# A change to a kernel

A Trainium2 kernel in raw Bass. Each change is traced through the code before it is run; then its result is given, and at the end why.

## The inputs

The reference program's inputs, by name, type and shape:

~~~text
L0_attn_x: float32 [1, 4096, 256]
L0_attn_Wq: float32 [256, 256]
L0_attn_bq: float32 [256]
L0_attn_Wk: float32 [2, 256, 256]
L0_attn_bk: float32 [2, 256]
L0_attn_Wv: float32 [2, 256, 256]
L0_attn_bv: float32 [2, 256]
L0_attn_Wo: float32 [256, 256]
L0_attn_bo: float32 [256]
L0_attn_ln_g: float32 [256]
L0_attn_ln_b: float32 [256]
L0_ffn_gate_w: float32 [256, 8]
L0_ffn_bias: float32 [8]
L0_ffn_up_w: float32 [8, 256, 1024]
L0_ffn_up_b: float32 [8, 1024]
L0_ffn_down_w: float32 [8, 1024, 256]
L0_ffn_down_b: float32 [8, 256]
L0_ffn_sw_up: float32 [256, 1024]
L0_ffn_sb_up: float32 [1024]
L0_ffn_sw_down: float32 [1024, 256]
L0_ffn_sb_down: float32 [256]
L0_c: float32 [1, 256]
L0_wmod: float32 [256, 1536]
~~~

## The kernel

This version passes the check below. Parts that the changes do not touch are left out, as marked.

~~~python
# ... lines 1 to 3 stand in the diff
ALU = mybir.AluOpType
ACT = mybir.ActivationFunctionType
F32 = mybir.dt.float32
F32R = mybir.dt.float32r
BF16 = mybir.dt.bfloat16
U32 = mybir.dt.uint32
I32 = mybir.dt.int32
AX = mybir.AxisListType
P = 128
N, C = 4096, 256
NT = N // P
TG = 4
NG = NT // TG
CK = C // P
HEADS, D = 16, 16
KV = 2
E, TOPK = 8, 2
INNER = 4 * C
MK = INNER // P
TR = 2 * P
REG = N + TR
# ... lines 25 to 31 left out
EPS_LN, EPS = 1e-5, 1e-6
HALF = 512
SRAW = 229312 - 2 * CK * INNER * 4
class Map:
    def __init__(self, nc, start):
        self.nc, self.at = nc, start
# ... lines 38 to 45 left out
def adaln_block(nc, x, Wq, bq, Wk, bk, Wv, bv, Wo, bo, ln_g, ln_b, gate_w, gate_b, up_w, up_b,
# ... lines 47 to 49 left out
    sem = lambda name: ctx.enter_context(nc.semaphore(name))
# ... lines 51 to 57 left out
    def wait(eng, semaphore, value):
        eng.wait_ge(semaphore, value)
        if not isinstance(value, int):
            eng.sem_inc(waited, 1)
# ... lines 62 to 77 stand in the diff
    one_f = keep("one_f", [P, P], F32)
    x_at = keep.at
    X = keep("X", [P, NT, C], F32)
    mv1 = keep("mv1", [P, NT, 2], F32)
    rs1 = keep("rs1", [P, 4, NT], F32)
    gate_a = keep("gate_a", [P, C], F32)
    scale_b = keep("scale_b", [P, C], F32)
    shift_b = keep("shift_b", [P, C], F32)
    gate_fb = keep("gate_fb", [P, C], F32)
    bo_row = keep("bo_row", [P, C], F32)
    sbd_row = keep("sbd_row", [P, C], F32)
    idt = keep("idt", [P, NT], U32)
# ... lines 90 to 96 stand in the diff
    etab = keep("etab", [P, ETL], I32)
    ktab = keep("ktab", [P, ETL], I32)
    stab = keep("stab", [P, ETL], I32)
    rtab = keep("rtab", [P, ETL], I32)
    ntab = keep("ntab", [P, ETL], I32)
    vtab = keep("vtab", [P, ETL - FULL], I32)
    ubias = keep("ubias", [P, E * MK], F32)
    phase = keep.at
    att = Map(nc, phase)
    su = att("su", [P, 2, CK, INNER], F32R)
# ... lines 107 to 114 stand in the diff
    bq_col = att("bq_col", [P, CK], F32)
    tri = att("tri", [P, P], BF16)
    one_b = att("one_b", [P, P], BF16)
    q_at = att.at
# ... lines 119 to 150 left out
    gw_raw = b1("gw_raw", [P, CK, E], F32)
# ... lines 152 to 159 left out
    sq_a = Map(nc, SRAW)("sq_a", [P, TG, CK, HALF], F32)
    b2 = Map(nc, after_q)
    q5 = b2("q5", [P, CK, HALF], F32)
    sq_c = b2("sq_c", [P, CK, HALF], F32)
    nq = b2("nq", [P, 2, NG * TG * HEADS], F32)
    square_of = lambda g: (sq_a[:, 3], sq_a[:, 2], ksq[:], sq_c[:], sq_a[:, 0], sq_a[:, 1], sq_a[:, 2], sq_a[:, 3])[g]
    DONE = 3
    NQ = TG * HEADS
# ... lines 168 to 176 left out
    c_col = b1("c_col", [P, CK], F32)
    c_act = b1("c_act", [P, CK], F32)
    s_col = b1("s_col", [P, CK], F32)
# ... lines 180 to 186 stand in the diff
    x_in = [sem(f"x_in{g}") for g in range(5)]
    x_of = (0, 1, 2, 3, 3, 4, 4, 4)
    (consts, c_silu, c_spread, mod_mm, mod_ok, wt_mm, wa_ok, w_hi1, w_lo1, kb_mm, kb_ok, qb_mm, qb_ok, pool0,
# ... lines 190 to 201 left out
    later = lambda g, n: not isinstance(g, int) or g >= n
# ... lines 203 to 207 left out
    with ExitStack() as mem, nc.Block(no_gpsimd_drain=True) as block:
# ... lines 209 to 212 left out
        def _(sp):
# ... lines 214 to 217 left out
            sp.dma_start(X[:, 0:TG], x_v[:, 0:TG]).then_inc(x_in[0], 16)
            sp.dma_start(bk_row[:], bk.rearrange("k c -> (k c)").partition_broadcast(P)).then_inc(ld_b, 16)
            sp.dma_start(bq_col[:], bq.rearrange("(k p) -> p k", p=P)).then_inc(ld_b, 16)
            for g in (1, 2):
                sp.dma_start(X[:, TG * g:TG * g + TG], x_v[:, TG * g:TG * g + TG]).then_inc(x_in[x_of[g]], 16)
# ... lines 223 to 225 left out
            for g in (3, 4):
                sp.dma_start(X[:, TG * g:TG * g + TG], x_v[:, TG * g:TG * g + TG]).then_inc(x_in[x_of[g]], 16)
# ... lines 228 to 234 stand in the diff
                (gw_raw[:], gate_w.rearrange("(k p) e -> p k e", p=P)),
                (ub_raw[:], up_b.rearrange("e (m p) -> (e m) p", p=P)),
            ):
                sp.dma_start(dst, src).then_inc(ld_row, 16)
            for g in range(5, NG):
                sp.dma_start(X[:, TG * g:TG * g + TG], x_v[:, TG * g:TG * g + TG]).then_inc(x_in[x_of[g]], 16)
# ... lines 241 to 246 left out
        def _(pool):
            step = [0]
            def link(ins):
                step[0] += 1
                ins.then_inc(pool0, 1)
                pool.wait_ge(pool0, step[0])
# ... lines 253 to 263 left out
            for k in range(CK):
                ins = nc.gpsimd.affine_select(out=eye2[:, k], in_=eye2[:, k], compare_op=ALU.not_equal, fill=1.0,
                                              base=P * k, pattern=[[-1, C]], channel_multiplier=1)
            link(ins)
            nc.gpsimd.memset(expo[:, 0], 0.5)
            nc.gpsimd.memset(expo[:, 1], -0.5).then_inc(consts, 1)
# ... lines 270 to 276 stand in the diff
                                         base=0, pattern=[[-D, P // D]], channel_multiplier=1))
            link(nc.gpsimd.affine_select(out=heads[:], in_=heads[:], compare_op=ALU.is_ge, fill=0.0,
                                         base=D - 1, pattern=[[D, P // D]], channel_multiplier=-1))
            bl = blocks[:].rearrange("p (h d) -> p h d", d=D)
            link(nc.gpsimd.affine_select(out=bl, in_=one_f[:].rearrange("p (h d) -> p h d", d=D),
                                         compare_op=ALU.is_ge, fill=0.0,
                                         base=0, pattern=[[-D, P // D], [0, D]], channel_multiplier=1))
            link(nc.gpsimd.affine_select(out=bl, in_=bl, compare_op=ALU.is_ge, fill=0.0,
                                         base=D - 1, pattern=[[D, P // D], [0, D]], channel_multiplier=-1))
            link(nc.gpsimd.iota(idt[:], [[1, NT]], base=0, channel_multiplier=NT))
            link(nc.gpsimd.iota(idb[:, :, 0:1], [[1, NT], [0, 1]], base=BIG, channel_multiplier=NT,
                                allow_small_or_imprecise_dtypes=True))
            link(nc.gpsimd.iota(idb[:, :, 1:2], [[2, NT], [0, 1]], base=1, channel_multiplier=2 * NT,
                                allow_small_or_imprecise_dtypes=True))
            link(nc.gpsimd.iota(iota_e[:], [[1, E]], base=0, channel_multiplier=0,
                                allow_small_or_imprecise_dtypes=True))
            link(nc.gpsimd.iota(reg_e[:], [[REG, E]], base=0, channel_multiplier=0,
# ... lines 294 to 301 stand in the diff
                nc.gpsimd.tensor_tensor(wA[:, 3 + i], wA[:, 3 + i], eye2[:], ALU.add).then_inc(v_eye, 1)
            rstd(2)
# ... lines 304 to 327 left out
            def split(n):
# ... lines 329 to 335 left out
                nc.gpsimd.tensor_tensor(w[:, 1], src, f32(w[:, 0]), ALU.subtract).then_inc(sw_lo, 1)
# ... lines 337 to 345 left out
        def _(act):
# ... lines 347 to 451 left out
            nc.scalar.activation(q5[:], qT[:, :, 0:HALF], ACT.Identity, bias=expo[:, 0, 0:1]).then_inc(q_pre, 1)
# ... lines 453 to 464 left out
        def _(pe):
# ... lines 466 to 557 left out
            def output():
                pe.wait_ge(row_cp, 1)
                weight(5, 0).then_inc(wo_mm, 1)
                pe.wait_ge(ld_row, 16 * N_ROW)
                pe.wait_ge(v_raw, 2)
                nc.tensor.transpose(psG[:, 2, 0:E * MK], ub_raw[:], ident[0:E * MK, 0:E * MK]).then_inc(ub_mm, 1)
# ... lines 564 to 645 left out
        def _(dve):
            def statistics(g):
                dve.wait_ge(x_in[x_of[g]], 16 * x_of.count(x_of[g]))
                for n in range(TG * g, TG * g + TG):
                    nc.vector.bn_stats(bn0[:, n], X[:, n]).then_inc(x_stat, 1)
# ... lines 651 to 667 left out
            nc.vector.tensor_copy(c_rows[:], c_act[:].unsqueeze(2).broadcast_to([P, CK, P])).then_inc(c_spread, 1)
# ... lines 669 to 674 left out
            nc.vector.tensor_copy(sa_rows[:], psG[:, 0, 0:CK].unsqueeze(2).broadcast_to([P, CK, P])).then_inc(mod_ok, 1)
# ... lines 676 to 699 left out
            def body(g, more):
# ... lines 701 to 705 left out
                def reduce(t):
                    dve.wait_ge(k_sq, TG * g + t + 1)
                    nc.vector.tensor_reduce(kss[:, t], ksq[:, t % 2].rearrange("p (h d) -> p h d", d=D),
                                            AX.X, ALU.add).then_inc(k_red, 1)
                n = [0]
                def link(ins):
                    n[0] += 1
                    ins.then_inc(k_inv, 1)
                    dve.wait_ge(k_inv, INVERSE * g + n[0])
# ... lines 715 to 718 left out
                if not g:
# ... lines 720 to 724 left out
                    dve.wait_ge(ld_row, 16 * N_ROW)
# ... lines 726 to 773 left out
            def chain(ins):
# ... lines 775 to 778 left out
            nc.vector.tensor_copy(nq[:, 0, 0:NQ], psT[:, 1, 0:NQ]).then_inc(nm_ev, 1)
# ... lines 780 to 803 left out
            nc.vector.tensor_copy(nq[:, 0, NQ:DONE * NQ], psT[:, 1, NQ:DONE * NQ]).then_inc(nm_ev, 1)
    oz = b2("oz", [P, TG, C], F32)
    bn2 = b2("bn2", [P, 2, TG, 6], F32)
    mv2 = b2("mv2", [P, 2, TG, 2], F32)
# ... lines 808 to 814 stand in the diff
    ghi = b2("ghi", [P, 3, HALF], F32R)
    glo = b2("glo", [P, 3, HALF], F32R)
# ... lines 817 to 837 stand in the diff
    ntl = b2("ntl", [P, E], F32)
    used = b2("used", [P, E], F32)
# ... lines 840 to 848 left out
    tcmp = gej[:].rearrange("p j e -> p (j e)")[:, 0:E * NT // 2].rearrange("p (e t) -> p e t", e=E)
    tabf = b2("tabf", [P, 4, ETL], F32)
    pari = b2("pari", [P, ETL], I32)
    cap = b2("cap", [P, E], F32)
# ... lines 853 to 876 left out
    def load_rows(sp, row, u):
        sp.dma_start(hin[:, u], hs[bass.ds(row, TR), 0:C].rearrange("(h p) c -> p h c", p=P)).then_inc(h_in[u], 16)
    def load_tails(sp, row, u):
        sp.dma_start(meta[:, u], hs[bass.ds(row, TR), C:ROW].rearrange("(h p) c -> p h c", p=P)).then_inc(m_in[u], 16)
    up_v = up_w.rearrange("e (k p) n -> e p k n", p=P)
    down_v = down_w.rearrange("e (k p) n -> e p k n", p=P)
    def weights(sp, e):
        sp.dma_start(raw_up[:], up_v[bass.ds(e, 1)].rearrange("a p k n -> p (a k) n")).then_inc(up_in, 16)
        sp.dma_start(raw_dn[:], down_v[bass.ds(e, 1)].rearrange("a p k n -> p (a k) n")).then_inc(dn_in, 16)
    def split_hi(act, n, s, which=(0, 1), halves=(0, 1)):
# ... lines 887 to 893 left out
    def split_lo(dve, n, s, which=(0, 1), halves=(0, 1)):
        for i in which:
            src = (raw_up, raw_dn)[i][:].rearrange("p k n -> p (k n)")
            hi, lo = [(wup, wdn)[i][s][:, a].rearrange("p k n -> p (k n)") for a in range(2)]
            for h in halves:
                at = slice(h * W // 2, (h + 1) * W // 2)
                dve.wait_ge(w_hi, 4 * n + 2 * i + h + 1)
                ins = nc.vector.tensor_tensor(lo[:, at], src[:, at], f32(hi[:, at]), ALU.subtract)
            if halves[-1] == 1:
# ... lines 903 to 912 stand in the diff
        body(1, 1, True, True)
        body(2, 0, True, True)
# ... lines 915 to 919 left out
    PASSES = ((0, 0), (0, 1), (1, 0))
    psY = ctx.enter_context(nc.psum_tensor("psY", [P, 2, HALF], F32))
    with ExitStack() as mem, nc.Block(no_gpsimd_drain=True) as block:
        psU = mem.enter_context(nc.psum_tensor("psU", [P, 2, HALF], F32))
# ... lines 924 to 930 stand in the diff
        def _(pe):
            def body(g, q, att_on, ffn_on):
                f, r = g - 1, 1 - q
                first = isinstance(g, int) and g == 0
# ... lines 935 to 950 left out
                def outs(h):
                    if not h:
                        pe.wait_ge(q_pre, g + 1)
                    if later(g, 1):
                        pe.wait_ge(th_lo, 2 * g) if h else pe.wait_ge(x_ev, 2 * g - 1)
# ... lines 956 to 961 left out
                def turn_z(k):
                    pe.wait_ge(zo_ok, TG * g + TG)
                    if later(g, 1):
                        pe.wait_ge(th_lo, 2 * g - 1 + k)
# ... lines 966 to 968 left out
                def attend(h):
                    if not h:
                        pe.wait_ge(o_ev, 2 * g + 1)
                        pe.wait_ge(tz_lo, 2 * g + 2)
# ... lines 973 to 980 left out
                    mm.then_inc(a_mm, 1)
                def turn_h(k):
                    pe.wait_ge(h2_ok, TG * g + TG)
                    pe.wait_ge(x_ev, 2 * g + 2)
                    for t in range(TG):
                        mm = nc.tensor.transpose(psZ[:, k, t * P:(t + 1) * P], h2[:, q, t, k * P:(k + 1) * P], ident[:])
                    mm.then_inc(th_mm, 1)
                def gate():
                    pe.wait_ge(th_lo, 2 * f + 2)
                    if later(f, 1):
                        pe.wait_ge(u_g, MK * f)
                    else:
# ... lines 993 to 1001 stand in the diff
                    wait(pe, gt_cp, f + 1)
# ... lines 1003 to 1010 stand in the diff
                    nc.tensor.matmul(psM[:, RANK:RANK + TG * E], tri[:], ohb[:].rearrange("p t e -> p (t e)"),
                                     start=True, stop=False, skip_group_check=True)
# ... lines 1013 to 1020 left out
                    mm.then_inc(rt_mm, 1)
                def up(m):
                    if later(f, 1) or m >= 2:
                        pe.wait_ge(u_g, MK * f + m - 1)
                    if m == 0:
                        pe.wait_ge(th_lo, 2 * f + 2)
# ... lines 1027 to 1065 left out
                if isinstance(g, int) and g == 1:
                    pe.wait_ge(gt_ev, 1)
# ... lines 1068 to 1103 left out
        def _(act):
            def body(g, q, att_on, ffn_on):
# ... lines 1106 to 1109 left out
                def gelu(m):
# ... lines 1111 to 1113 left out
                    nc.scalar.activation(gf[:, m % 2], psU[:, m % 2], ACT.Gelu, bias=sbu[:, m:m + 1]).then_inc(u_g, 1)
# ... lines 1115 to 1118 left out
                def query(n, o):
                    act.wait_ge(q_mm, CK * n + o + 1)
                    nc.scalar.activation(qT[:, o, HALF * n:HALF * n + HALF], (psU, psY)[n - LATER][:, o], ACT.Silu,
                                         bias=bq_col[:, o:o + 1]).then_inc(q_silu, 1)
                def square(n):
                    act.wait_ge(q_silu, CK * n + CK)
# ... lines 1125 to 1135 stand in the diff
                            split_hi(act, 0, 0, (0,), (m - 5,))
# ... lines 1137 to 1143 stand in the diff
                if first:
                    query(LATER, 0)
                if att_on:
# ... lines 1147 to 1172 left out
        def _(dve):
            def body(g, q, att_on, ffn_on):
                f, r = g - 1, 1 - q
                def tile(t):
                    return X[:, bass.ds(TG * g + t, 1), :].rearrange("p a c -> p (a c)")
                def norm_read(lo, hi):
# ... lines 1179 to 1187 stand in the diff
                    inv = nq[:, 1, bass.ds(NQ * g + 2 * h * HEADS, 2 * HEADS)].unsqueeze(2).broadcast_to([P, 2 * HEADS, D])
                    nc.vector.tensor_tensor(oz[:, 2 * h:2 * h + 2].rearrange("p t (h d) -> p (t h) d", d=D),
                                            out_bank[h].rearrange("p (h d) -> p h d", d=D), inv, ALU.mult
                                            ).then_inc(o_ev, 1)
                def out_stats(h):
                    wait(dve, o_ev, 2 * g + h + 1)
                    for t in (2 * h, 2 * h + 1):
                        nc.vector.bn_stats(bn2[:, 0, t], oz[:, t]).then_inc(self2, 1)
# ... lines 1196 to 1198 left out
                def out_norm():
                    dve.wait_ge(rstd2, 2 * g + 1)
                    for t in range(TG):
                        nc.vector.tensor_scalar(oz[:, t], oz[:, t], mv2[:, 0, t, 0:1], rs2[:, 0, 1, t:t + 1],
                                                ALU.subtract, ALU.mult).then_inc(zo_ok, 1)
                def low_z(k):
                    dve.wait_ge(tz_hi, 2 * g + k + 1)
                    nc.vector.tensor_tensor(zT[:, 1, k], psZ[:, k], f32(zT[:, 0, k]), ALU.subtract).then_inc(tz_lo, 1)
                def x_read(h):
                    dve.wait_ge(a_mm, 2 * g + h + 1)
                    dve.wait_ge(xb_ok, 16 * g + 16)
                    pair = X[:, bass.ds(TG * g + 2 * h, 2), :].rearrange("p t c -> p (t c)")
                    nc.vector.tensor_tensor(pair, sum_bank[h], pair, ALU.add).then_inc(x_ev, 1)
                    wait(dve, x_ev, 2 * g + h + 1)
                    for t in (2 * h, 2 * h + 1):
                        nc.vector.bn_stats(bn2[:, 1, t], tile(t)).then_inc(self2, 1)
# ... lines 1215 to 1224 stand in the diff
                def x_norm():
                    dve.wait_ge(rstd2, 2 * g + 2)
                    if later(g, 2):
                        dve.wait_ge(th_mm, 2 * g - 2)
                        dve.wait_ge(scat, 16 * TG * TOPK * (g - 1))
                    for t in range(TG):
                        wait(dve, z2_ok, TG * g + t + 1)
                        nc.vector.scalar_tensor_tensor(h2[:, q, t, 0:C], z2[:, t], rs2[:, 1, 1, t:t + 1], shift_b[:],
                                                       ALU.mult, ALU.add).then_inc(h2_ok, 1)
                def low_h(k):
                    dve.wait_ge(th_hi, 2 * g + k + 1)
                    nc.vector.tensor_tensor(h2T[:, q, 1, k], psZ[:, k], f32(h2T[:, q, 0, k]), ALU.subtract
                                            ).then_inc(th_lo, 1)
                def low_g(m):
                    if ffn_on:
                        dve.wait_ge(u_hi, MK * f + m + 1)
                        nc.vector.tensor_tensor(glo[:, m % 3], gf[:, m % 2], f32(ghi[:, m % 3]), ALU.subtract
                                                ).then_inc(u_lo, 1)
                ROUTE = 20
                n = [0]
# ... lines 1245 to 1304 stand in the diff
                    dve.wait_ge(d_mm, MK * f + MK)
                    if later(f, 1):
                        dve.wait_ge(sh_st, 16 * f)
                    for h in range(2):
                        nc.vector.scalar_tensor_tensor(sh[:, 2 * h:2 * h + 2],
                                                       psY[:, h].rearrange("p (t c) -> p t c", c=C), 0.1,
                                                       sbd_row[:].unsqueeze(1).broadcast_to([P, 2, C]),
                                                       ALU.mult, ALU.add).then_inc(sh_ev, 1)
                if not att_on:
# ... lines 1314 to 1320 stand in the diff
                    place()
                    low_g(1)
                    low_g(2)
                    dve.wait_ge(rt_dve, ROUTE * NG)
# ... lines 1325 to 1332 left out
                    low_g(6)
                    table_slots()
                    low_g(7)
# ... lines 1336 to 1380 stand in the diff
                ins.then_inc(rq_ok, 1)
                dve.wait_ge(rq_ok, nn[0])
            tn = [0]
            def link(ins):
                tn[0] += 1
                ins.then_inc(tb_d, 1)
                dve.wait_ge(tb_d, tn[0])
# ... lines 1388 to 1394 stand in the diff
                link(nc.vector.tensor_tensor(gecm[:], io_t[:].unsqueeze(2).broadcast_to([P, ETL, E]), per_tile(tend[:]),
                                             ALU.is_ge))
                last = gecm[:, :, 0:E - 1]
# ... lines 1398 to 1404 stand in the diff
                link(nc.vector.tensor_reduce(nxt[:], tsel[:], AX.X, ALU.add))
                link(nc.vector.scalar_tensor_tensor(nxt[:], nxt[:], float(E), nxt[:], ALU.is_lt, ALU.mult))
                link(nc.vector.tensor_tensor(nxt[:], nxt[:], used[:], ALU.mult))
# ... lines 1408 to 1415 left out
            def table_spans():
                last = gecm[:, :, 0:E - 1]
                link(nc.vector.tensor_scalar(jump[:], ntl[:], -float(TR), float(REG), ALU.mult, ALU.add))
# ... lines 1419 to 1425 stand in the diff
                last = gecm[:, :, 0:E - 1]
                link(nc.vector.tensor_tensor(gej[:, :, 0:E - 1], last, per_tile(dcap[:, 0:E - 1]), ALU.mult))
                link(nc.vector.tensor_reduce(tabf[:, 1], gej[:, :, 0:E - 1], AX.X, ALU.add))
                link(nc.vector.scalar_tensor_tensor(tabf[:, 1], tabf[:, 1], cap[:, 0:1], nomf[:], ALU.add, ALU.min))
# ... lines 1430 to 1442 left out
            pf_ok = sem("pf_ok")
            staggered(dve, body)
        @block.gpsimd
        def _(pool):
            def body(g, q, att_on, ffn_on):
                f, r = g - 1, 1 - q
                def rstd(i):
# ... lines 1450 to 1452 left out
                    nc.gpsimd.tensor_tensor(rs2[:, i, 1], rs2[:, i, 0], expo[:, 1, 0:TG], ALU.pow).then_inc(rstd2, 1)
                def bias(g):
                    xg = X[:, bass.ds(TG * g, TG), :]
                    pool.dma_start(xg, bo_row[:].unsqueeze(1).broadcast_to([P, TG, C]), accum_op=ALU.add
                                   ).then_inc(xb_ok, 16)
                def scatter():
                    if isinstance(f, int) and f == 0:
                        pool.wait_ge(pad_st, 16 * E)
                    wait(pool, pos_ok, f + 1)
# ... lines 1462 to 1478 stand in the diff
                n[0] += 1
                ins.then_inc(tb_pool, 1)
                wait(pool, tb_pool, n[0])
            link(nc.gpsimd.iota(io_t[:], [[1, ETL]], base=0, channel_multiplier=0,
                                allow_small_or_imprecise_dtypes=True))
            link(nc.gpsimd.iota(io_k[:], [[0, E], [TR, NT // 2]], base=0, channel_multiplier=0,
                                allow_small_or_imprecise_dtypes=True))
# ... lines 1486 to 1495 left out
        def _(sp):
            sp.wait_ge(tb_c, 1)
            for e in range(E):
                sp.dma_start(hs[e * REG:e * REG + TR, :].rearrange("(h p) c -> p h c", p=P),
                             prow[:].unsqueeze(1).broadcast_to([P, 2, ROW])).then_inc(pad_st, 16)
# ... lines 1501 to 1503 left out
            for f in range(NG - 1):
                sp.wait_ge(sh_ev, 2 * f + 2)
                sp.dma_start(shd_v[:, bass.ds(TG * f, TG), :], sh[:]).then_inc(sh_st, 16)
                sp.wait_ge(x_ev, 2 * f + 2)
                sp.dma_start(xr_v[:, bass.ds(TG * f, TG), :], X[:, bass.ds(TG * f, TG), :]).then_inc(x_st, 16)
            sp.wait_ge(x_ev, 2 * NG)
            sp.dma_start(xr_v[:, TG * (NG - 1):NT, :], X[:, TG * (NG - 1):NT, :]).then_inc(x_st, 16)
# ... lines 1511 to 1514 left out
            sp.wait_ge(scat, 16 * TG * TOPK * NG)
# ... lines 1516 to 1540 left out
    MC = MK // 2
    def tiles(eng, body, last=None):
# ... lines 1543 to 1563 left out
    with ExitStack() as mem, nc.Block(no_gpsimd_drain=True) as block:
        psU = mem.enter_context(nc.psum_tensor("psUp", [P, MC, HALF], F32))
# ... lines 1566 to 1568 left out
        def _(sp):
# ... lines 1570 to 1597 left out
            sp.dma_start(shd_v[:, TG * (NG - 1):NT, :], sh[:]).then_inc(sh_st, 16)
            sp.dma_start(dbias[:], down_b.partition_broadcast(P)).then_inc(db_in, 16)
# ... lines 1600 to 1665 left out
        def _(act):
# ... lines 1667 to 1678 left out
            def chunk(j, u, e, c):
# ... lines 1680 to 1682 left out
                for m in range(2):
                    nc.scalar.activation(gu[:, c % 2, m], psU[:, c, m * TR:(m + 1) * TR], ACT.Gelu,
                                         bias=ubias[:, bass.ds(e * MK + 2 * c + m, 1)]).then_inc(eu_g, 1)
# ... lines 1686 to 1701 left out
            def last(j):
# ... lines 1703 to 1723 left out
        def _(dve):
# ... lines 1725 to 1731 left out
            def low(j, u):
                dve.wait_ge(ht_hi, j + 1)
                nc.vector.tensor_tensor(eT[:, u, 1].rearrange("p k n -> p (k n)"), psH[:],
                                        f32(eT[:, u, 0].rearrange("p k n -> p (k n)")), ALU.subtract).then_inc(ht_lo, 1)
            def low_g(j, u, c):
                dve.wait_ge(eu_hi, MC * j + c + 1)
                nc.vector.tensor_tensor(gTl[:, u, 2 * c:2 * c + 2], gu[:, c % 2],
                                        f32(gTh[:, u, 2 * c:2 * c + 2]), ALU.subtract).then_inc(eu_lo, 1)
            def targets(j, u, i):
# ... lines 1741 to 1744 left out
                tok, half, hi = [meta[:, u, :, n:n + 1].rearrange("p h a -> p (h a)") for n in (E + 1, E + 2, E + 3)]
                nc.vector.scalar_tensor_tensor(own[:], hi, nomf[:, bass.ds(j, 1)], hi, ALU.is_ge, ALU.mult).then_inc(ix_c, 1)
# ... lines 1747 to 1750 left out
                nc.vector.scalar_tensor_tensor(widx[:, u], sec[:], float(BIG), half, ALU.mult, ALU.add).then_inc(ix_ok, 1)
                nc.vector.scalar_tensor_tensor(oidx[:, u], sec[:], -float(BIG), tok, ALU.mult, ALU.add).then_inc(ix_ok, 1)
            def result(j, u, e):
# ... lines 1754 to 1756 left out
                nc.vector.tensor_tensor(yc[:], psE[:, u].rearrange("p (h c) -> p h c", c=C),
                                        dbias[:, bass.ds(e, 1), :].broadcast_to([P, 2, C]), ALU.add).then_inc(ey_ev, 1)
# ... lines 1759 to 1797 left out
            def last(j):
# ... lines 1799 to 1836 left out
        def _(pool):
# ... lines 1838 to 1851 left out
            def body(j, u, more, i):
# ... lines 1853 to 1855 left out
                for h in range(2):
                    first = bass.IndirectOffsetOnAxis(ap=widx[:, u, h:h + 1], axis=0)
# ... lines 1858 to 1869 left out
            def last(j):
# ... lines 1871 to 1873 left out
            nc.gpsimd.iota(iota_h[:], [[P, 2]], base=0, channel_multiplier=1,
                           allow_small_or_imprecise_dtypes=True).then_inc(io_ok, 1)
# ... lines 1876 to 1899 left out
~~~

## The check

Each version is built for the chip and then run in the instruction-level simulator with its race detector on. The run must end, and the outputs must be finite and agree with the reference within bounds. A version can fail by a data race, a semaphore race, a deadlock, NaN or inf, wrong values, a read of memory that it has not written, or a refusal by the build. The simulator fills memory that was never written with NaN and refuses most reads of bytes that still belong to an earlier tile.

## Change 1, to the kernel above

~~~diff
--- before.py
+++ after.py
@@ -1,3 +1,4 @@
+import math
 from contextlib import ExitStack
 import concourse.bass as bass
 from concourse import mybir
@@ -62,16 +63,18 @@
     def inverse_guess(link, y, x, t):
         link(nc.vector.tensor_scalar(t.bitcast(I32), x.bitcast(I32), 1, None, ALU.logical_shift_right))
         link(nc.vector.tensor_scalar(y.bitcast(I32), t.bitcast(I32), -1.0, float(0x5F3759DF), ALU.mult, ALU.add))
-    def inverse_step(link, y, x, t, n):
+    def inverse_slope(link, y, x, t):
         link(nc.vector.tensor_tensor(t, y, y, ALU.mult))
         link(nc.vector.scalar_tensor_tensor(t, x, -0.5, t, ALU.mult, ALU.mult))
+    def inverse_move(link, y, t, n):
         if n == 2:
             link(nc.vector.scalar_tensor_tensor(t, y, -EPS, t, ALU.mult, ALU.add))
         link(nc.vector.scalar_tensor_tensor(y, t, 1.5, y, ALU.add, ALU.mult))
     def inverse_norm(link, y, x, t):
         inverse_guess(link, y, x, t)
         for n in range(3):
-            inverse_step(link, y, x, t, n)
+            inverse_slope(link, y, x, t)
+            inverse_move(link, y, t, n)
     INVERSE = 12
     keep = Map(nc, -(-nc.sbuf_base // 64) * 64)
     ident = keep("ident", [P, P], F32)
@@ -90,7 +93,8 @@
     idb = keep("idb", [P, NT, 2], F32)
     rowf = keep("rowf", [P, ETL], F32)
     nomf = keep("nomf", [P, ETL], F32)
-    run = keep("run", [P, E], F32)
+    runs = keep("runs", [P, 2, E], F32)
+    run = runs[:, 0]
     expo = keep("expo", [P, 2, 128], F32)
     iota_e = keep("iota_e", [P, E], F32)
     reg_e = keep("reg_e", [P, E], F32)
@@ -107,8 +111,8 @@
     sd = att("sd", [P, 2, MK, C], F32R)
     wo_at = att.at
     wo = att("wo", [P, 2, CK, C], F32R)
-    gw = att("gw", [P, 2, CK, E], F32R)
-    gb_row = att("gb_row", [P, E], F32)
+    gw = att("gw", [P, CK, 2, E], F32R)
+    gb_col = att("gb_col", [P, 1], F32)
     sbu = att("sbu", [P, MK], F32)
     state = att("state", [P, CK, P], F32)
     heads = att("heads", [P, P // D], F32)
@@ -180,7 +184,7 @@
     sa_col = b1("sa_col", [P, CK], F32)
     sa_rows = b1("sa_rows", [P, CK, P], F32)
     assert b1.at <= SRAW, (b1.at, SRAW)
-    N_ROW = 9
+    N_ROW = 10
     ld_c, ld_ma, ld_mb, ld_b, ld_row, ld_sh, ld_v = [sem(n) for n in (
         "ld_c", "ld_ma", "ld_mb", "ld_b", "ld_row", "ld_sh", "ld_v")]
     ld_w = [sem(f"ld_w{i}") for i in range(3)]
@@ -228,7 +232,8 @@
             for dst, src in (
                 (bv_row[:], bv.rearrange("k c -> (k c)").partition_broadcast(P)),
                 (bo_row[:], bo.partition_broadcast(P)), (sbd_row[:], sb_down.partition_broadcast(P)),
-                (gb_row[:], gate_b.partition_broadcast(P)),
+                (gb_col[0:E], gate_b.rearrange("(e a) -> e a", a=1)),
+                (gb_col[E:2 * E], gate_b.rearrange("(e a) -> e a", a=1)),
                 (lng_col[:], ln_g.rearrange("(k p) -> p k", p=P)),
                 (lnb_col[:], ln_b.rearrange("(k p) -> p k", p=P)),
                 (sbu[:], sb_up.rearrange("(k p) -> p k", p=P)),
@@ -270,7 +275,8 @@
             rstd(0)
             nc.gpsimd.memset(one_b[:], 1.0)
             link(nc.gpsimd.memset(one_f[:], 1.0))
-            nc.gpsimd.memset(run[:], 0.0)
+            nc.gpsimd.memset(run, 0.0)
+            nc.gpsimd.iota(runs[:, 1], [[REG, E]], base=0, channel_multiplier=0, allow_small_or_imprecise_dtypes=True)
             link(nc.gpsimd.affine_select(out=tri[:], in_=one_b[:], compare_op=ALU.is_gt, fill=0.0, base=0,
                                          pattern=[[1, P]], channel_multiplier=-1))
             link(nc.gpsimd.affine_select(out=heads[:], in_=one_f[:, :P // D], compare_op=ALU.is_ge, fill=0.0,
@@ -294,8 +300,9 @@
                                 allow_small_or_imprecise_dtypes=True))
             rstd(1)
             pool.wait_ge(ld_row, 16 * N_ROW)
-            link(nc.gpsimd.tensor_copy(gw[:, 0], gw_raw[:]))
-            nc.gpsimd.tensor_tensor(gw[:, 1], gw_raw[:], f32(gw[:, 0]), ALU.subtract)
+            link(nc.gpsimd.tensor_copy(gw[:, :, 0], gw_raw[:]))
+            nc.gpsimd.tensor_tensor(gw[:, :, 1], gw_raw[:], f32(gw[:, :, 0]), ALU.subtract)
+            nc.gpsimd.tensor_scalar(gb_col[0:2 * E], gb_col[0:2 * E], 0.5, None, ALU.mult)
             nc.gpsimd.tensor_scalar(sbd_row[:], sbd_row[:], 0.1, None, ALU.mult)
             for i in range(KV):
                 pool.wait_ge(v_raw, i + 1)
@@ -808,7 +815,7 @@
     rs2 = b2("rs2", [P, 2, 2, TG], F32)
     zT = b2("zT", [P, 2, CK, HALF], F32R)
     z2 = b2("z2", [P, TG, C], F32)
-    lgT = z2[0:E, 0:HALF // C].rearrange("e a c -> e (a c)")
+    lgT = z2[0:2 * E, 0:HALF // C].rearrange("e a c -> e (a c)")
     assert b2.at <= late_at, (b2.at, late_at)
     b2 = Map(nc, late_at)
     gf = b2("gf", [P, 2, HALF], F32)
@@ -817,21 +824,24 @@
     assert b2.at >= late_end, (b2.at, late_end)
     h2 = b2("h2", [P, 2, TG, ROW], F32)
     lg = b2("lg", [P, TG, E], F32)
-    sc = b2("sc", [P, TG, E], F32)
+    ex = b2("ex", [P, TOPK, TG], F32)
+    sc = b2("sc", [P, TOPK, TG], F32)
+    inv_e = b2("inv_e", [P, TOPK, TG], F32)
     h2T = b2("h2T", [P, 2, 2, CK, HALF], F32R)
     sh = b2("sh", [P, TG, C], F32)
     mx = b2("mx", [P, TG, E], F32)
     ix = b2("ix", [P, TG, E], U32)
-    ixf = b2("ixf", [P, TG, TOPK], F32)
+    ixf = b2("ixf", [P, TOPK, TG], F32)
     oh = b2("oh", [P, TOPK, TG, E], F32)
     ohb = b2("ohb", [P, TG, E], BF16)
     rk = b2("rk", [P, TG, E], F32)
-    rk2 = b2("rk2", [P, TG, E], F32)
-    pf = b2("pf", [P, TG, TOPK], F32)
-    post = b2("post", [P, 2, TG, TOPK], U32)
+    rk2 = b2("rk2", [P, TOPK, TG, E], F32)
+    pf = b2("pf", [P, TOPK, TG], F32)
+    post = b2("post", [P, 2, TOPK, TG], U32)
+    sg = b2("sg", [P, TOPK, TG], F32)
     dn = b2("dn", [P, 2, TG], F32)
-    wt = b2("wt", [P, TG, TOPK], F32)
-    wd = b2("wd", [P, 2, TG, E], F32)
+    wt = b2("wt", [P, TOPK, TG], F32)
+    wd = b2("wd", [P, TOPK, TG, E], F32)
     io_t = b2("io_t", [P, ETL], F32)
     io_v = b2("io_v", [P, ETL - FULL], F32)
     io_k = b2("io_k", [P, E, NT // 2], F32)
@@ -903,10 +913,10 @@
                 ins.then_inc(w_ok, 1)
     names = ("o_mm", "o_ev", "stat2", "self2", "rse2",
              "rstd2", "zo_ok", "tz_mm", "tz_hi", "tz_lo", "xb_ok", "a_mm", "x_ev", "z2_ok", "h2_set", "h2_ok",
-             "th_mm", "th_hi", "th_lo", "gt_row", "gt_cp", "gt_mm", "gt_ev", "gt_sc", "rt_dve", "rt_oh", "rt_mm", "pos_ok",
+             "th_mm", "th_hi", "th_lo", "gt_row", "gt_cp", "gt_mm", "gt_ev", "mx_ok", "ex_ok", "sg_ok", "rt_dve", "rt_oh", "rt_mm", "pos_ok",
              "scat", "u_mm", "u_g", "u_hi", "u_lo", "d_mm", "sh_ev", "sh_st", "x_st", "zero_st")
     (o_mm, o_ev, stat2, self2, rse2, rstd2, zo_ok, tz_mm, tz_hi,
-     tz_lo, xb_ok, a_mm, x_ev, z2_ok, h2_set, h2_ok, th_mm, th_hi, th_lo, gt_row, gt_cp, gt_mm, gt_ev, gt_sc, rt_dve, rt_oh,
+     tz_lo, xb_ok, a_mm, x_ev, z2_ok, h2_set, h2_ok, th_mm, th_hi, th_lo, gt_row, gt_cp, gt_mm, gt_ev, mx_ok, ex_ok, sg_ok, rt_dve, rt_oh,
      rt_mm, pos_ok, scat, u_mm, u_g, u_hi, u_lo, d_mm, sh_ev, sh_st, x_st, zero_st) = [sem(n) for n in names]
     def staggered(eng, body):
         body(0, 0, True, False)
@@ -924,7 +934,7 @@
         psZ = mem.enter_context(nc.psum_tensor("psZ", [P, 2, HALF], F32))
         psO = mem.enter_context(nc.psum_tensor("psO", [P, HALF], F32))
         psM = mem.enter_context(nc.psum_tensor("psM", [P, HALF], F32))
-        GATE, RANK, TOTAL = 64, 96, 128
+        GATE, RANK, TOTAL = 64, 128, 160
         out_bank = (psO[:], psZ[:, 0])
         sum_bank = (psO[:], psZ[:, 1])
         @block.tensor
@@ -993,9 +1003,9 @@
                         pe.wait_ge(q_silu, CK * NG)
                     n = 0
                     for k in range(CK):
-                        for a, b in PASSES:
-                            mm = nc.tensor.matmul(psU[0:E, 1], gw[:, b, k], h2T[:, r, a, k],
-                                                  start=(n == 0), stop=(n == 5))
+                        for a in range(2):
+                            mm = nc.tensor.matmul(psU[0:2 * E, 1], gw[:, k].rearrange("p b e -> p (b e)"), h2T[:, r, a, k],
+                                                  start=(n == 0), stop=(n == 2 * CK - 1))
                             n += 1
                     mm.then_inc(gt_row, 1)
                 def turn_gate():
@@ -1003,8 +1013,8 @@
                     if isinstance(f, int) and f == 0:
                         pe.wait_ge(nm_ev, 2)
                     for t in range(TG):
-                        mm = nc.tensor.transpose(psM[:, GATE + t * E:GATE + (t + 1) * E],
-                                                 lgT[:, t * P:(t + 1) * P], ident[0:E, 0:E])
+                        mm = nc.tensor.transpose(psM[:, GATE + t * 2 * E:GATE + (t + 1) * 2 * E],
+                                                 lgT[:, t * P:(t + 1) * P], ident[0:2 * E, 0:2 * E])
                     mm.then_inc(gt_mm, 1)
                 def rank():
                     pe.wait_ge(rt_oh, f + 1)
@@ -1125,11 +1135,7 @@
                     nc.scalar.activation(square_of(n), qT[:, :, HALF * n:HALF * n + HALF], ACT.Square,
                                          bias=expo[:, 0, 0:1]).then_inc(sq_ok, 1)
                 first = isinstance(g, int) and g == 0
-                def score():
-                    act.wait_ge(gt_ev, f + 1)
-                    nc.scalar.activation(sc[:], lg[:], ACT.Sigmoid).then_inc(gt_sc, 1)
                 if not att_on:
-                    score()
                     for m in range(MK):
                         gelu(m)
                         if m in (5, 6):
@@ -1137,7 +1143,6 @@
                     return
                 if ffn_on:
                     gelu(0)
-                    score()
                     gelu(1)
                     gelu(2)
                     gelu(3)
@@ -1179,9 +1184,15 @@
                     dve.wait_ge(nm_mm, hi)
                     nc.vector.tensor_copy(nq[:, 0, lo * NQ:hi * NQ], psM[:, lo * NQ:hi * NQ]).then_inc(nm_ev, 1)
                     dve.wait_ge(nm_ev, 3)
-                def norms_inverse(lo, hi):
+                def norms_guess(lo, hi):
                     at = slice(lo * NQ, hi * NQ)
-                    inverse_norm(chain, nq[:, 1, at], nq[:, 0, at], oz[:].rearrange("p t c -> p (t c)")[:, at])
+                    inverse_guess(chain, nq[:, 1, at], nq[:, 0, at], spare[lo][:, 0:(hi - lo) * NQ])
+                def norms_slope(lo, hi):
+                    at = slice(lo * NQ, hi * NQ)
+                    inverse_slope(chain, nq[:, 1, at], nq[:, 0, at], spare[lo][:, 0:(hi - lo) * NQ])
+                def norms_move(n, lo, hi):
+                    at = slice(lo * NQ, hi * NQ)
+                    inverse_move(chain, nq[:, 1, at], spare[lo][:, 0:(hi - lo) * NQ], n)
                 first = isinstance(g, int) and g == 0
                 def out_read(h):
                     dve.wait_ge(o_mm, 2 * g + h + 1)
@@ -1215,10 +1226,10 @@
                     for t in (2 * h, 2 * h + 1):
                         wait(dve, self2, 8 * g + TG + t + 1)
                         nc.vector.bn_aggr(mv2[:, 1, t], bn2[:, 1, t]).then_inc(stat2, 1)
-                def x_mean():
-                    if later(g, 1):
+                def x_mean(h):
+                    if later(g, 1) and not h:
                         dve.wait_ge(h2_ok, TG * g)
-                    for t in range(TG):
+                    for t in (2 * h, 2 * h + 1):
                         wait(dve, stat2, 8 * g + TG + t + 1)
                         nc.vector.scalar_tensor_tensor(z2[:, t], tile(t), mv2[:, 1, t, 0:1], scale_b[:],
                                                        ALU.subtract, ALU.mult).then_inc(z2_ok, 1)
@@ -1245,60 +1256,66 @@
                 def step(ins):
                     n[0] += 1
                     ins.then_inc(rt_dve, 1)
+                def settled():
                     wait(dve, rt_dve, ROUTE * f + n[0])
                 def gate_copy():
                     dve.wait_ge(gt_row, f + 1)
                     dve.wait_ge(h2_ok, TG * f + TG)
-                    nc.vector.tensor_copy(lgT, psU[0:E, 1]).then_inc(gt_cp, 1)
+                    nc.vector.tensor_scalar(lgT, psU[0:2 * E, 1], gb_col[0:2 * E, 0:1], None, ALU.add).then_inc(gt_cp, 1)
                 def gate_read():
                     dve.wait_ge(gt_mm, f + 1)
-                    nc.vector.tensor_tensor(lg[:], psM[:, GATE:GATE + TG * E].rearrange("p (t e) -> p t e", e=E),
-                                            gb_row[:].unsqueeze(1).broadcast_to([P, TG, E]), ALU.add
-                                            ).then_inc(gt_ev, 1)
-                def best():
-                    wait(dve, gt_sc, f + 1)
+                    parts = psM[:, GATE:GATE + TG * 2 * E].rearrange("p (t b e) -> p t b e", b=2, e=E)
+                    nc.vector.tensor_reduce(lg[:], parts.rearrange("p t b e -> p t e b"), AX.X, ALU.add).then_inc(gt_ev, 1)
+                def tops():
+                    dve.wait_ge(gt_ev, f + 1)
                     for t in range(TG):
-                        step(nc.vector.max(mx[:, t], sc[:, t]))
+                        step(nc.vector.max(mx[:, t], lg[:, t]))
+                    settled()
+                    nc.vector.sem_inc(mx_ok, 1)
+                def places():
                     for t in range(TG):
-                        step(nc.vector.max_index(ix[:, t], mx[:, t], sc[:, t]))
-                def choose():
-                    choose_two()
-                    choose_rest()
+                        step(nc.vector.max_index(ix[:, t], mx[:, t], lg[:, t]))
                 def choose_two():
-                    step(nc.vector.tensor_copy(ixf[:], ix[:, :, 0:TOPK]))
-                    for k in range(TOPK):
-                        step(nc.vector.tensor_tensor(oh[:, k], iota_e[:].unsqueeze(1).broadcast_to([P, TG, E]),
-                                                     ixf[:, :, k:k + 1].broadcast_to([P, TG, E]), ALU.is_equal))
+                    settled()
+                    step(nc.vector.tensor_copy(ixf[:], ix[:, :, 0:TOPK].rearrange("p t k -> p k t")))
+                    settled()
+                    step(nc.vector.tensor_tensor(oh[:], iota_e[:].unsqueeze(1).unsqueeze(1).broadcast_to([P, TOPK, TG, E]),
+                                                 ixf[:].unsqueeze(3).broadcast_to([P, TOPK, TG, E]), ALU.is_equal))
+                    settled()
                     nc.vector.tensor_tensor(ohb[:], oh[:, 0], oh[:, 1], ALU.add).then_inc(rt_oh, 1)
                 def choose_rest():
-                    step(nc.vector.tensor_tensor(dn[:, 0], mx[:, :, 0], mx[:, :, 1], ALU.add))
-                    step(nc.vector.tensor_scalar(dn[:, 0], dn[:, 0], EPS, None, ALU.add))
+                    wait(dve, sg_ok, f + 1)
+                    step(nc.vector.reciprocal(sg[:], sc[:]))
+                    settled()
+                    step(nc.vector.scalar_tensor_tensor(dn[:, 0], sg[:, 0], EPS, sg[:, 1], ALU.add, ALU.add))
+                    settled()
                     step(nc.vector.reciprocal(dn[:, 1], dn[:, 0]))
-                    step(nc.vector.scalar_tensor_tensor(wt[:], mx[:, :, 0:TOPK], 0.1,
-                                                        dn[:, 1].unsqueeze(2).broadcast_to([P, TG, TOPK]),
+                    settled()
+                    step(nc.vector.scalar_tensor_tensor(wt[:], sg[:], 0.1, dn[:, 1].unsqueeze(1).broadcast_to([P, TOPK, TG]),
                                                         ALU.mult, ALU.mult))
                     if isinstance(f, int) and f == 0:
                         dve.wait_ge(h2_set, 1)
-                    for k in range(TOPK):
-                        last = nc.vector.tensor_tensor(wd[:, k], oh[:, k], wt[:, :, k:k + 1].broadcast_to([P, TG, E]),
-                                                       ALU.mult)
-                    step(last)
-                    nc.vector.tensor_tensor(h2[:, r, :, C + 1:C + 1 + E], wd[:, 0], wd[:, 1], ALU.add)
                     nc.vector.tensor_copy(h2[:, r, :, C:C + 1].bitcast(U32), idt[:, bass.ds(TG * f, TG)].unsqueeze(2))
                     nc.vector.tensor_copy(h2[:, r, :, C + E + 1:C + E + 3], idb[:, bass.ds(TG * f, TG)])
+                    settled()
+                    step(nc.vector.tensor_tensor(wd[:], oh[:], wt[:].unsqueeze(3).broadcast_to([P, TOPK, TG, E]), ALU.mult))
+                    settled()
+                    nc.vector.tensor_tensor(h2[:, r, :, C + 1:C + 1 + E], wd[:, 0], wd[:, 1], ALU.add)
                 def place():
                     dve.wait_ge(rt_mm, f + 1)
                     step(nc.vector.tensor_tensor(rk[:], psM[:, RANK:RANK + TG * E].rearrange("p (t e) -> p t e", e=E),
-                                                 run[:].unsqueeze(1).broadcast_to([P, TG, E]), ALU.add))
-                    step(nc.vector.tensor_tensor(rk[:], rk[:], reg_e[:].unsqueeze(1).broadcast_to([P, TG, E]), ALU.add))
-                    step(nc.vector.tensor_tensor(run[:], psM[:, TOTAL:TOTAL + E], run[:], ALU.add))
-                    for k in range(TOPK):
-                        nc.vector.tensor_tensor(rk2[:], rk[:], oh[:, k], ALU.mult).then_inc(pf_ok, 1)
-                        dve.wait_ge(pf_ok, 2 * TOPK * f + 2 * k + 1)
-                        nc.vector.tensor_reduce(pf[:, :, k], rk2[:], AX.X, ALU.add).then_inc(pf_ok, 1)
-                        dve.wait_ge(pf_ok, 2 * TOPK * f + 2 * k + 2)
-                    nc.vector.tensor_tensor(h2[:, r, :, C + E + 3:C + E + 4], pf[:, :, 0:1], pf[:, :, 1:2], ALU.max)
+                                                 runs[:, 1:2].broadcast_to([P, TG, E]), ALU.add))
+                    settled()
+                    step(nc.vector.tensor_tensor(rk2[:], oh[:], rk[:].unsqueeze(1).broadcast_to([P, TOPK, TG, E]), ALU.mult))
+                    step(nc.vector.tensor_tensor(runs[:], runs[:], psM[:, TOTAL:TOTAL + E].unsqueeze(1).broadcast_to([P, 2, E]),
+                                                 ALU.add))
+                    settled()
+                    step(nc.vector.tensor_reduce(pf[:], rk2[:], AX.X, ALU.add))
+                    settled()
+                    nc.vector.tensor_tensor(h2[:, r, :, C + E + 3:C + E + 4], pf[:, 0].unsqueeze(2), pf[:, 1].unsqueeze(2),
+                                            ALU.max)
                     step(nc.vector.tensor_copy(post[:, r], pf[:]))
+                    settled()
                     assert n[0] == ROUTE
                     nc.vector.sem_inc(pos_ok, 1)
                 def shared_read(f):
@@ -1314,7 +1331,8 @@
                     gate_copy()
                     shared_read(f - 1)
                     gate_read()
-                    best()
+                    tops()
+                    places()
                     choose_two()
                     low_g(0)
                     choose_rest()
@@ -1336,45 +1354,70 @@
                     table_next()
                     split_lo(dve, 0, 0, (0,), (1,))
                     return
+                second = isinstance(g, int) and g == 1
+                third = isinstance(g, int) and g == 2
+                if first:
+                    norms_guess(1, 3)
                 out_read(0)
                 if ffn_on:
                     gate_copy()
                 out_stats(0)
+                if first:
+                    norms_slope(1, 3)
+                    norms_move(0, 1, 3)
                 if ffn_on:
                     gate_read()
                     if later(f, 1):
                         shared_read(f - 1)
+                low_g(0)
                 out_read(1)
-                low_g(0)
                 out_stats(1)
+                if first:
+                    norms_slope(1, 3)
+                    norms_move(1, 1, 3)
+                low_g(1)
                 if ffn_on:
-                    best()
-                low_g(1)
-                if isinstance(g, int) and g == 1:
+                    tops()
+                if second:
                     norm_read(3, NG)
+                if third:
+                    norms_slope(3, NG)
                 out_norm()
                 low_g(2)
+                if first:
+                    norms_slope(1, 3)
+                    norms_move(2, 1, 3)
+                if ffn_on:
+                    places()
+                if second:
+                    norms_guess(3, NG)
+                    norms_slope(3, NG)
+                    norms_move(0, 3, NG)
+                    norms_slope(3, NG)
+                if third:
+                    norms_move(2, 3, NG)
                 low_z(0)
                 low_z(1)
-                if first:
-                    norms_inverse(1, 3)
                 low_g(3)
                 if ffn_on:
-                    choose()
+                    choose_two()
+                    choose_rest()
                 x_read(0)
                 low_g(4)
+                x_mean(0)
+                if second:
+                    norms_move(1, 3, NG)
                 x_read(1)
-                x_mean()
+                x_mean(1)
                 low_g(5)
-                low_g(6)
-                x_norm()
-                low_g(7)
                 if ffn_on:
                     place()
+                x_norm()
+                low_g(6)
+                low_g(7)
                 low_h(0)
                 low_h(1)
-                if isinstance(g, int) and g in (1, 2):
-                    norms_inverse(*((3, 5), (5, NG))[g - 1])
+            spare = {1: sh[:].rearrange("p t c -> p (t c)"), 3: sq_a[:, 0].rearrange("p k n -> p (k n)")}
             nn = [INVERSE]
             def chain(ins):
                 nn[0] += 1
@@ -1388,7 +1431,7 @@
             per_tile = lambda a: a.unsqueeze(1).broadcast_to([P, ETL, a.shape[-1]])
             def table_experts():
                 dve.wait_ge(tb_c, 1)
-                link(nc.vector.tensor_tensor(tcmp, run[:].unsqueeze(2).broadcast_to([P, E, NT // 2]), io_k[:], ALU.is_gt))
+                link(nc.vector.tensor_tensor(tcmp, run.unsqueeze(2).broadcast_to([P, E, NT // 2]), io_k[:], ALU.is_gt))
                 link(nc.vector.tensor_reduce(ntl[:], tcmp, AX.X, ALU.add))
                 link(nc.vector.tensor_tensor(tsel[:], upto[:], ntl[:].unsqueeze(1).broadcast_to([P, E, E]), ALU.mult))
                 link(nc.vector.tensor_reduce(tend[:], tsel[:], AX.X, ALU.add))
@@ -1398,7 +1441,7 @@
                 link(nc.vector.tensor_reduce(tabf[:, 0], last, AX.X, ALU.add))
                 nc.vector.tensor_copy(etab[:], tabf[:, 0]).then_inc(tab_ok, 1)
             def table_used():
-                link(nc.vector.tensor_scalar(used[:], run[:], 0.0, None, ALU.is_gt))
+                link(nc.vector.tensor_scalar(used[:], run, 0.0, None, ALU.is_gt))
                 link(nc.vector.tensor_tensor(tbeg[:], tend[:], ntl[:], ALU.subtract))
                 link(nc.vector.tensor_tensor(tsel[:], tend[:].unsqueeze(2).broadcast_to([P, E, E]),
                                              tend[:].unsqueeze(1).broadcast_to([P, E, E]), ALU.is_ge))
@@ -1419,7 +1462,7 @@
                 link(nc.vector.tensor_tensor(gej[:, :, 0:E - 1], last, per_tile(jump[:, 0:E - 1]), ALU.mult))
                 link(nc.vector.tensor_reduce(tabf[:, 2], gej[:, :, 0:E - 1], AX.X, ALU.add))
                 link(nc.vector.scalar_tensor_tensor(nomf[:], io_t[:], float(TR), tabf[:, 2], ALU.mult, ALU.add))
-                link(nc.vector.tensor_scalar(cap[:], run[:], -float(TR), 0.0, ALU.add, ALU.max))
+                link(nc.vector.tensor_scalar(cap[:], run, -float(TR), 0.0, ALU.add, ALU.max))
                 link(nc.vector.tensor_tensor(cap[:], cap[:], reg_e[:], ALU.add))
                 link(nc.vector.tensor_tensor(dcap[:, 0:E - 1], cap[:, 1:E], cap[:, 0:E - 1], ALU.subtract))
             def table_rows():
@@ -1462,17 +1505,27 @@
                     for t in range(TG):
                         for k in range(TOPK):
                             nc.gpsimd.indirect_dma_start(
-                                out=hs[:, :], out_offset=bass.IndirectOffsetOnAxis(ap=post[:, r, t, k:k + 1], axis=0),
+                                out=hs[:, :], out_offset=bass.IndirectOffsetOnAxis(ap=post[:, r, k, t:t + 1], axis=0),
                                 in_=h2[:, r, t], in_offset=None).then_inc(scat, 16)
+                def growth():
+                    wait(pool, mx_ok, f + 1)
+                    nc.gpsimd.tensor_tensor(ex[:], inv_e[:], mx[:, :, 0:TOPK].rearrange("p t k -> p k t"), ALU.pow
+                                            ).then_inc(ex_ok, 1)
+                    wait(pool, ex_ok, f + 1)
+                    nc.gpsimd.tensor_scalar(sc[:], ex[:], 1.0, None, ALU.add).then_inc(sg_ok, 1)
                 if att_on:
                     if isinstance(g, int) and g == 0:
                         bias(0)
                     rstd(0)
+                if ffn_on:
+                    growth()
+                if att_on:
                     rstd(1)
                 if att_on and not (isinstance(g, int) and g == NG - 1):
                     bias(g + 1)
                 if ffn_on:
                     scatter()
+            nc.gpsimd.memset(inv_e[:], float(math.exp(-1.0)))
             nc.gpsimd.memset(h2[:, :, :, C:ROW], 0.0).then_inc(h2_set, 1)
             n = [0]
             def link(ins):
~~~

### Trace

1. The hunks, in order.
- `import math`; the inverse step splits into slope and move.
- `run` becomes `runs[:, 0]` of `[P, 2, E]`.
- `gw` becomes `[P, CK, 2, E]`; `gb_row` becomes `gb_col`; `N_ROW` goes 9 to 10.
- Pool setup gains an iota on `runs[:, 1]` and a halving of `gb_col[0:16]`.
- `lgT` takes 16 partitions. `ex`, `sc`, `inv_e`, `ixf`, `rk2`, `pf`, `post`, `sg`, `wt` are reshaped or new.
- Semaphores `mx_ok`, `ex_ok`, `sg_ok` replace `gt_sc`.
- psM columns: `GATE, RANK, TOTAL = 64, 128, 160`.
- The gate matmul makes 4 passes into 16 rows, and the transpose is 16 wide.
- ACT loses `score()`.
- DVE: norm inverses are spread over bodies 0 to 2, `x_mean(h)` is split, `settled()` is separate from `step`, routing is rewritten, and `place()` moves before `x_norm()`.
- Table code uses `run` without `[:]`.
- Pool: `post` index order, `growth()`, `inv_e` memset.

2. Norm inverses. `inverse_guess` has 2 links, slope 2, and move 1, 1, 2, so 2 + 6 + 4 = 12, which matches `INVERSE = 12`. Body 0 runs guess, slope, move 0, slope, move 1, slope, move 2 on columns 64 to 192. Body 1 runs guess, slope, move 0, slope, move 1 on 192 to 512, and body 2 runs slope, move 2. `out_read` in body 3 is the first reader of column 192. Scratch `sh` holds 1024 floats against 128, and `sq_a[:, 0]` holds 1024 against 320. `sh` is first written for its own use by `shared_read(0)` in body 2, after body 0 is done with it. `sq_a[:, 0]` held a square, and `norm_read` waits `nm_mm` at `NG` before the guess writes there. This closes.

3. Loads. The `ld_row` transfers are bv, bo, sbd, gb twice, lng, lnb, sbu, gw_raw, ub_raw: 10, equal to `N_ROW`. Pool halves `gb_col[0:16]` after `pool.wait_ge(ld_row, 16 * N_ROW)`. Rows 0 to 7 and 8 to 15 each carry half the bias, and `gate_read` sums both rows, giving the whole bias. Partitions 16 and up are never written, but `gate_copy` reads only `gb_col[0:2 * E]`.

4. Gate. The lhsT is `[P, 16]`, the output `psU[0:16, 1]`, and n runs 0 to 3 with stop at `2 * CK - 1` = 3. The product adds lo times lo, which is harmless. The transposes write psM 64 to 128, rank 128 to 160, total 160 to 168, and norms 3 to 7 occupy 192 to 512, so the columns do not meet. `gate_read` reads `p t e b`, three free dimensions, and reduces b. Does `lgT` in `z2[:, 0:2]` collide with `x_mean(0)`? `gate_read` waits `gt_mm`, so the transposes have finished before that later write.

5. Route count. tops 4, places 4, choose_two 2, choose_rest 5 (reciprocal, sum, reciprocal, wt, wd), place 5 (rk, rk2, runs, pf, post): 20, equal to `ROUTE`. Each dependent read has `settled()` in front: `mx` before `places`, `ix` before `ixf`, `ixf` before `oh`, `rk` before `rk2`, `rk2` before `pf`. `runs` is updated only after the rk read has settled. `runs[:, 1]` starts at REG*e and grows by the same totals, so it equals run + reg_e. Four-dimensional operands such as `oh` have three free dimensions, within the three-dimensional pattern layout that the Trainium skill's page on DVE scalar operands and state names for a tensor-tensor form.

6. Sigmoid. `inv_e` to the power x is exp(-x), plus 1, then the reciprocal. Top-two of logits equals top-two of sigmoids, being monotone. Could pool and DVE lock? Pool order is rstd(0), growth, rstd(1). DVE does tops before `out_norm` and waits `sg_ok` in `choose_rest` before `x_read(0)`. Growth needs only `mx_ok`, so there is no cycle. For reuse, `mx` of the next f is written after DVE waited `sg_ok`, which follows the pool read of `mx`.

7. DVE order against PE. `place()` waits `rt_mm` f+1 and now precedes low_g(6) and low_g(7). Whether PE issues `rank()` before work that needs those is in left-out lines, so this stays open.

8. `place()` before `x_norm()`. What does moving it do to `scat`? `x_norm` in body g ≥ 2 runs `dve.wait_ge(scat, 16 * TG * TOPK * (g - 1))`, that is 128(g-1). Each scatter adds 8 transfers × 16 = 128. The wait is meant to cover scatters f = 0 to g-2. The pool's gate is `wait(pool, pos_ok, f + 1)`, directly followed by the transfer loop, and `pos_ok` is incremented at the end of `place()`.
Before the change, body 2 waited `scat` ≥ 128 first, then ran place(1), then pos_ok became 2 and pool issued scatter 1. At that wait only scatter 0 had been issued: 128 was the whole total.
After the change, body 2 runs place(1), pos_ok becomes 2, and pool may issue eight transfers of scatter 1 while DVE stands at `scat` ≥ 128.

9. Does anything else hold scatter 1 back until scatter 0 has landed? Pool in body 2 runs rstd(0), growth, rstd(1), bias(3), scatter. rstd(1) follows x statistics, growth follows `mx_ok`, and no printed line on this path waits `scat`. DVE's previous `scat` wait would be in body 1, but `later(g, 2)` is false there. The `th_mm` waits concern PE's transposes. Pool queue order is no help: the Trainium skill's DMA page says transfers through the same engine are not ordered in completion, and that when two in flight share a semaphore, the later one's early increments can fill the earlier one's count. If seven transfers of scatter 0 have landed (112), sixteen increments from scatter 1 can bring 128.

10. A middle trip, g = 5: the wait is 512, meant for f = 0 to 3. The preceding wait in body 4 was 384, itself with scatter 3 possibly in flight. Scatter 4 becomes releasable when place(4) sets pos_ok 5, before the 512 wait. The same ambiguity recurs. In body 7 the wait is 768, with scatter 6 released by pos_ok 7. The memory behind it is real: `h2[:, q]` is read by scatter g-2 and rewritten by `x_norm`, so an early pass is also a possible data race. The final wait at `16 * TG * TOPK * NG` is a total and stays sound.

11. Other reuse under the move: place(f) writes `post[:, r]` and the h2 tail, last read by scatter f-2 = g-3. The wait in x_norm(g-1) is 128(g-2), meant for scatters to g-3. It would close, but it suffers the same weakness.

12. Space, in raw bytes before `Map` rounds each buffer up to a multiple of 64: `rk2` grows by 128 bytes, `ex`, `inv_e`, `sg` add 32 each, `sc` shrinks by 96, and `gb_col` shrinks. Growth is small.

13. Weighing. Arithmetic, counts, PSUM columns and the growth handshake hold. Releasing `pos_ok` before the `scat` wait leaves increments of scatter g-1 unordered with a wait meant for scatter g-2. It follows from printed lines and recurs from body 2 on. The PE order of `rank()` is a lesser unknown. The forecast is a semaphore race on `scat`, met first in body 2, with the `h2` overwrite as its consequence.

Verdict before the run: it fails with a semaphore race (chance of passing: 17 in 100).

### Result

The version failed with a semaphore race.

~~~text
SemaphoreRace: Pool (I-5577) increments semaphore 222:scat from 128 to 144 and is not ordered after DVE (I-4546)'s wait for it >= 128, which can be met by Pool (I-5539) (incremented it to 16), Pool (I-5542) (incremented it to 32), Pool (I-5545) (incremented it to 48), Pool (I-5548) (incremented it to 64), Pool (I-5551) (incremented it to 80), Pool (I-5554) (incremented it to 96), Pool (I-5557) (incremented it to 112), Pool (I-5560) (incremented it to 128) and also by Pool (I-5542) (incremented it to 32), Pool (I-5545) (incremented it to 48), Pool (I-5548) (incremented it to 64), Pool (I-5551) (incremented it to 80), Pool (I-5554) (incremented it to 96), Pool (I-5557) (incremented it to 112), Pool (I-5560) (incremented it to 128) and this update: on hardware the wait may pass after either.
~~~

## Trying a fix

Steps 8 and 9 found it: DVE I-4546 is body 2's `scat` wait in `x_norm`, I-5539 to I-5560 are scatter 0, and I-5577 opens scatter 1, which `place()` released. The wait must precede `pos_ok`; hoisting it keeps the new order.

~~~diff
--- before.py
+++ after.py
@@ -1238,5 +1238,4 @@
                     if later(g, 2):
                         dve.wait_ge(th_mm, 2 * g - 2)
-                        dve.wait_ge(scat, 16 * TG * TOPK * (g - 1))
                     for t in range(TG):
                         wait(dve, z2_ok, TG * g + t + 1)
@@ -1411,4 +1410,6 @@
                 x_mean(1)
                 low_g(5)
+                if later(g, 2):
+                    dve.wait_ge(scat, 16 * TG * TOPK * (g - 1))
                 if ffn_on:
                     place()
~~~

Scatter g-1 is now issued only after `pos_ok`, which DVE raises after the wait, so its increments are ordered behind it in every trip. The wait still precedes the `h2` rewrite and now also the `post` write. It needs only scatter g-2, released one body earlier, so no cycle appears. No count or space changes. The remaining risk is a later fault that this race hid, in left-out PE or SP lines. Chance of passing: 84 in 100.

The patched version passed the check.

The run confirms the hoisted wait with `place()` still ahead of `x_norm()`; it was not run on a chip. The patch cures the fault, giving up the overlap of `place()` with the previous scatter's landing. By the same ordering, directly before `nc.vector.sem_inc(pos_ok, 1)` is another place for the wait, under the same `later(g, 2)` condition; it was not run. "The wait must precede `pos_ok`" is too strict: a Pool wait for the total of the earlier scatters, ahead of the next scatter, would also order the increments. "In every trip" is too wide: body 1 and the `not att_on` body reach `place()` without this wait. Body 1 releases scatter 0, which every later DVE `scat` wait counts, and no printed DVE `scat` wait follows the release in the `not att_on` body.

## Why change 1 failed

For a wait for at least a count, an uncounted increment is safe when ordered after the wait or after the counted increments. The message applies that rule, and the hazard is the one that the Trainium skill's DMA page describes. Before the change, `x_norm()` waited before `place()` could release the next scatter; after it, the increments of that scatter are ordered after neither.

A chip could meet the fault: the DMA engines post their increments separately and nothing is ordered across engines, so one engine's increments from scatter 1 can stand in for another's missing ones from scatter 0. The early pass then lets `x_norm` overwrite `h2[:, q]` while scatter 0 still reads it. That harm was not run on hardware.

The trace in hindsight. The forecast was right; steps 8 and 9 decided it. Step 7 rested on left-out PE lines; the failing result does not settle it, but the patched version keeps `place()` before `low_g(6)` and ended in the simulator. Step 6 assumed that the left-out lines of `rstd` add no cycle, which that pass supports likewise. The weakness for `post` in step 11 comes from the same fault, and the patched version lacks it.

To carry over. When a reorder moves a signal that releases the next batch of DMAs ahead of a wait on their shared completion semaphore, check that the waited value is still the total of every increment that can have been released by then, or that every further increment is ordered after the wait or after the increments that it counts.
